# A change to a kernel

A Trainium2 kernel in raw Bass. Each change is traced through the code before it is run; then its result is given, and at the end why.

## The inputs

From the reference program:

~~~python
kernel_name = 'mk_adj_resnorm_d1_adj_r2_649efa'
_drawn_inputs = setup_inputs
def setup_inputs(seed: int=0):
    np.random.seed(seed)
    _w = jnp.asarray
    def _rec_inputs():
        import jax
        import jax.numpy as jnp
        _gk = jax.random.key(seed)
        x = -0.000929 + 1 * jax.random.normal(jax.random.fold_in(_gk, 1), (8192, 128), jnp.float32)
        _w = (1.0 + jnp.arange(8192, dtype=jnp.float32)) ** (-0.5)
        _w = _w / _w.mean()
        _pij = jnp.clip(0.00195312 * _w[:, None] * _w[None, :], 0.0, 1.0)
        _a = jax.random.uniform(jax.random.fold_in(_gk, 2), (8192, 8192)) < _pij
        _af = _a.astype(jnp.float32)
        adj = _af
        return (x, adj)
    x, adj = _rec_inputs()
    def _L0_gnn_setup():
        import jax, jax.numpy as jnp
        import numpy as np
        N, IN_DIM, OUT_DIM, HEADS = (2048, 128, 128, 4)
        D_K = OUT_DIM // HEADS
        NEG_SLOPE = 0.2
        key = jax.random.key(seed)
        k1, k2, k3, k4, k5 = jax.random.split(key, 5)
        H = jax.random.normal(k1, (N, IN_DIM), dtype=jnp.float32)
        A = jax.random.randint(k2, (N, N), 0, 2).astype(jnp.float32)
        W = jax.random.normal(k3, (OUT_DIM, IN_DIM), dtype=jnp.float32) * (1.0 / np.sqrt(IN_DIM))
        a_l = jax.random.normal(k4, (HEADS, D_K), dtype=jnp.float32) * 0.1
        a_r = jax.random.normal(k5, (HEADS, D_K), dtype=jnp.float32) * 0.1
        return {'H': H, 'A': A, 'W': W, 'a_l': a_l, 'a_r': a_r}
    _L0_gnn_all = _L0_gnn_setup()
    _L0_gnn_in = {k: v for k, v in _L0_gnn_all.items() if k in ('W', 'a_l', 'a_r')}
    del _L0_gnn_all
    return {'x': x, 'adj': adj, 'L0_gnn_W': _L0_gnn_in['W'], 'L0_gnn_a_l': _L0_gnn_in['a_l'], 'L0_gnn_a_r': _L0_gnn_in['a_r']}
def setup_inputs(seed=0):
    import zlib
    import numpy as np
    out = dict(_drawn_inputs(seed))
    spreads = {}
    factors = {}
    for name, (base, spread) in spreads.items():
        noise = np.random.default_rng([zlib.crc32(name.encode()), seed]).standard_normal(out[name].shape)
        drawn = base * np.exp(spread * noise) if base else spread * noise
        out[name] = jnp.asarray(drawn.astype(out[name].dtype))
    for name, factor in factors.items():
        out[name] = (out[name] * factor).astype(out[name].dtype)
    return out
~~~

## The kernel

This version passes the check below. Parts that the changes do not touch are left out, as marked.

~~~python
import numpy as np
import concourse.bass as bass
from concourse import mybir
from contextlib import ExitStack
def gat_kernel(nc, x, adj, W, a_l, a_r, out):
    fp32, bf16, fp8, i16, i32 = mybir.dt.float32, mybir.dt.bfloat16, mybir.dt.float8e4, mybir.dt.int16, mybir.dt.int32
    ALU, ACT, AX = mybir.AluOpType, mybir.ActivationFunctionType, mybir.AxisListType
    P = 128
    N, D = x.shape
    H, DK = a_l.shape
    SLOPE, EPS = 0.2, 1e-5
    NT = N // P
    SUB = 8
    HALF = SUB * P
    CHUNK = 2 * HALF
    NC = N // CHUNK
    JC = 2 * SUB
    STEPS = NT // 2
    BITS = 4
    QUADS = NT // BITS
    E = DK + 1
    S3 = 3 * E
    VW = 2 * S3
    WH = H * DK + 2 * H
    XG = NT // 4
    G = 8
    NG = NT // G
    EVERY_STEPS = STEPS // NG
    BIG = 2.0 ** 100
    BIT_VALUE = [2.0 ** -6, 2.0 ** -5, 2.0 ** -3, 2.0]
    FACTOR = [0.125 / v for v in BIT_VALUE]
    UNITS = [[(0, half, 2 * pair + u) for u in range(2)] for half in range(2) for pair in range(2)]
    UNITS += [[(c, u, h) for u in range(2)] for c in range(1, NC) for h in range(H)]
    PASSES = len(UNITS)
    JUST_MADE = 2
    Q = PASSES * STEPS
    WHERE = [(w, s) for w in range(PASSES) for s in range(STEPS)]
    def narrow(w):
        return UNITS[w][0][2] != UNITS[w][1][2]
    BLOCKS = [(0, half, m) for half in range(2) for m in range(QUADS)] + [(c, half, m) for c in range(1, NC) for m in range(QUADS) for half in range(2)]
    NB = len(BLOCKS)
# ... lines 42 to 56 stand in the diff
        return [(i, u) for i in range(2) for u in range(2)] if narrow(w) else [(i, None) for i in range(2)]
    def on_vector(q):
        w, s = WHERE[q]
# ... lines 60 to 77 stand in the diff
    IN_BANK = [PB] * (FIRST_BANKS + 1) + [PB - 1] * 3
    BANKS = len(IN_BANK)
    START = [sum(IN_BANK[:b]) for b in range(BANKS)]
    PLACE = [(b, k) for b in range(BANKS) for k in range(IN_BANK[b])]
    assert len(PLACE) == ITEMS
    ctx = ExitStack()
    with ctx:
        def sb(name, shape, dt):
            return ctx.enter_context(nc.sbuf_tensor(name, shape, dt))
        def sem(name):
            return ctx.enter_context(nc.semaphore(name))
# ... lines 89 to 94 left out
        cmask = sb("cmask", [P, CR, 2, 2, HALF], fp8)
        vring = sb("vring", [P, VR, 2, 2 * VW], bf16)
        rtab = sb("rtab", [P, NT, 2 * H], fp32)
        uu = sb("uu", [P, NC, 2, H, JC], fp32)
        identf = sb("identf", [P, P], fp32)
# ... lines 100 to 107 left out
        acc = sb("acc", [P, ITEMS, E], fp32)
# ... lines 109 to 111 left out
        wgt = sb("wgt", [P, ITEMS], fp32)
        st = sb("st", [P, JC, 6], fp32)
        mv = sb("mv", [P, JC, 2], fp32)
        epsc = sb("epsc", [P, 2 * JC], fp32)
        vrs = sb("vrs", [P, JC], fp32)
        nmr = sb("nmr", [P, JC], fp32)
# ... lines 118 to 121 left out
        pm = late[:, 0:ITEMS * DK].rearrange("p (i d) -> p i d", d=DK)
        ov, em = (late[:, (2 + k) * JC * DK:(3 + k) * JC * DK].rearrange("p (i d) -> p i d", d=DK) for k in range(2))
        zz = late[:, 4 * JC * DK:4 * JC * DK + JC * D].rearrange("p (j d) -> p j d", d=D)
# ... lines 125 to 131 left out
        lcols = small[:, 0:NT * H].rearrange("p (c n) -> p c n", c=NC)
        lrw = small[:, NT * H:2 * NT * H].rearrange("p (c h j) -> p c h j", h=H, j=JC)
        tl = small[:, 2 * NT * H:3 * NT * H].rearrange("p (c h j) -> p c h j", h=H, j=JC)
        um = small[:, 3 * NT * H:5 * NT * H].rearrange("p (b c n) -> p b c n", b=2, c=NC)
        dr = small[:, 5 * NT * H:6 * NT * H].rearrange("p (t h) -> p t h", h=H)
# ... lines 137 to 150 stand in the diff
        rmax1_done, rmax_done, rtab_done, dr_done = sem("rmax1_done"), sem("rmax_done"), sem("rtab_done"), sem("dr_done")
        vv_done, tl_done, um_done, uu_done = sem("vv_done"), sem("tl_done"), sem("um_done"), sem("uu_done")
        v_prod, v_hi, v_rest, v_mid, v_lo = (sem(s) for s in ("v_prod", "v_hi", "v_rest", "v_mid", "v_lo"))
        v_out = [sem(f"v_out{k}") for k in range(VS)]
        a_loaded = [sem("a_loaded0"), sem("a_loaded1")]
        tr_done, evac_done, pack_made, diag_done = sem("tr_done"), sem("evac_done"), sem("pack_made"), sem("diag_done")
        v_in = [sem(f"v_in{k}") for k in range(VR)]
        lrow_in, cmp_act, cmp_dve = [sem("lrow_in0"), sem("lrow_in1")], sem("cmp_act"), sem("cmp_dve")
        b_ready, c_ready, half_done, mm_done, bank_free = (sem(s) for s in ("b_ready", "c_ready", "half_done", "mm_done", "bank_free"))
# ... lines 160 to 165 stand in the diff
                eng.wait_ge(s, value)
        def rows_of(c, half):
            return slice(c * CHUNK + half * HALF, c * CHUNK + (half + 1) * HALF)
# ... lines 169 to 176 stand in the diff
                for part in parts:
                    rows = adj[rows_of(c, half), m * BITS * P:(m + 1) * BITS * P][part * HALF // 2:(part + 1) * HALF // 2]
                    sp.dma_start(abuf[:, n % 2, part * SUB // 2:(part + 1) * SUB // 2],
                                 rows.rearrange("(j p) m -> p j m", p=P)).then_inc(a_loaded[n % 2], 16)
            def store_l(c):
                sp.wait_ge(l_copied, c + 1)
                sp.dma_start(l_dram[c].rearrange("h j p -> (h j) p"), l_t[0:H * JC, c]).then_inc(l_stored, 16)
            def load_lrow(w):
                if w >= 2:
                    sp.wait_ge(cmp_act, (w - 1) * STEPS)
                    sp.wait_ge(cmp_dve, ON_VECTOR[(w - 1) * STEPS])
                c, half, h = UNITS[w][0]
                if narrow(w):
                    src = l_dram[c:c + 1, h:h + 2, half * SUB:(half + 1) * SUB].rearrange("o u j n -> o u (j n)").to_broadcast([P, 2, HALF])
                    sp.dma_start(lrow[:, w % 2], src).then_inc(lrow_in[w % 2], 16)
                else:
                    src = l_dram[c:c + 1, h].rearrange("o j n -> o (j n)").to_broadcast([P, CHUNK])
                    sp.dma_start(lrow[:, w % 2].rearrange("p u n -> p (u n)"), src).then_inc(lrow_in[w % 2], 16)
# ... lines 195 to 206 left out
            def store_v(n):
                h, g = 2 * (n // NG), n % NG
                sp.wait_ge(v_lo, n + 1)
                sp.dma_start(v_dram[h:h + 2, :, G * g:G * g + G].rearrange("u q t w -> q u (t w)"),
                             vt[:, n % VS].rearrange("q u t b e -> q u (t b e)")).then_inc(v_out[n % VS], 16)
            def as_bytes(rows, c, half, s):
                return rows[rows_of(c, half), :].rearrange("(j s w) d -> s w j d", s=2, w=P // 2)[s]
            def load_xr(c, half):
                for s in range(2):
                    sp.dma_start(zz[s::2, half * SUB:(half + 1) * SUB], as_bytes(x, c, half, s)).then_inc(xr_in, 16)
            def store_y(c, half, rows_done):
                sp.wait_ge(y_ready, rows_done)
                for s in range(2):
                    sp.dma_start(as_bytes(out, c, half, s), zz[s::2, half * SUB:(half + 1) * SUB]).then_inc(y_stored, 16)
            sp.dma_start(w_nat[:, :], W[:, :]).then_inc(w_in, 16)
            sp.dma_start(acol[:, 0:1], a_l.rearrange("h (k o) -> (h k) o", o=1)).then_inc(a_in, 16)
# ... lines 223 to 233 stand in the diff
            loaded, turned = 2, AHEAD
            for q in range(Q):
                w, s = WHERE[q]
                while loaded < NB and loaded - 1 <= turned:
                    load_block(loaded)
# ... lines 239 to 253 left out
                if w % 4 == 0 and w > 0:
                    c = w // 4
                    if s == 24:
                        for half in range(2):
                            if (c - 1, half) != (0, 0):
                                store_y(c - 1, half, ROWS_DONE[c + 1])
                    if s == 28:
                        sp.wait_ge(y_stored, 32 * 2 * c)
# ... lines 262 to 269 stand in the diff
            pe.wait_ge(consts, 1)
            pe.wait_ge(w_in, 16)
            nc.tensor.transpose(psum[:, BANKS - 1, 0:P], w_nat[:, :], identf[:, :]).then_inc(w_tr, 1)
            pe.wait_ge(ablk_done, 1)
# ... lines 274 to 283 stand in the diff
                wait(pe, wh_copied, 2 * (g - 1))
                wait(pe, lc_done, g - 1)
                for j in range(4):
                    last = nc.tensor.matmul(psum[:, 2 + 2 * (g % 2) + j // 2, (j % 2) * WH:(j % 2 + 1) * WH], x_t[:, g % 2, j], w_t[:, :],
                                            start=(j % 2 == 0), stop=True, skip_group_check=True)
# ... lines 289 to 298 stand in the diff
                pe.wait_ge(a_loaded[n % 2], 32 * (n // 2 + 1))
                wait(pe, evac_done, n)
                for k in range(BITS):
                    for j in range(SUB):
                        block_hi = abuf[:, n % 2, j, k * P:(k + 1) * P].bitcast(bf16)[:, 1::2]
                        last = nc.tensor.matmul(trp[:, j * P // 2:(j + 1) * P // 2], block_hi, pack[:, k], start=(k == 0 and j == 0), stop=True,
                                                skip_group_check=True)
                last.then_inc(tr_done, 1)
            for g in range(XG + 1):
                if g < XG:
                    turn_x(g)
                if g > 0:
# ... lines 311 to 324 stand in the diff
                def product(mask, u, j, b, values):
                    bank, at = PLACE[(b * 2 + u) * SUB + j]
                    opening = s == 0 and bank not in opened
                    if opening:
                        opened.add(bank)
                        wait(pe, bank_free, BANKS * (w - 1) + bank + 1)
# ... lines 331 to 342 left out
                else:
                    pe.wait_ge(v_in[q % VR], 16 * ((q - JUST_MADE * STEPS) // VR + 1))
                pe.wait_ge(b_ready, q + 1)
                for i, u, j in ORDER:
                    last = product(bmask[:, q % BR, u, i], u, j, 0, values(u, i, 0))
                last.then_inc(half_done, 1)
                for n in TURNED[q]:
                    turn_block(n)
                pe.wait_ge(c_ready, q + 1)
                for i, u, j in ORDER:
                    last = product(cmask[:, q % CR, u, i], u, j, 1, values(u, i, 1))
# ... lines 354 to 360 stand in the diff
        def _(act):
            def copy_wh(g):
                act.wait_ge(lc_done, g + 1)
                if g == 0:
                    act.wait_ge(ones_set, 4)
                for b in range(2):
                    at = G * (g // 2) + g % 2 + 4 * b
# ... lines 368 to 377 stand in the diff
                if c == 0 and half == 1:
                    act.wait_ge(uu_done, 2)
                    act.wait_ge(v_prod, NG + 1)
                if c == 1:
                    act.wait_ge(v_prod, JUST_MADE * NG)
                if c > 1:
                    act.wait_ge(c_ready, last_reader(c - 2, half, m) + 1)
                nc.scalar.copy(acache[:, c % 2, half, m].bitcast(i16), trp[:, :]).then_inc(evac_done, 1)
            def part(n, e, src, done):
                nc.scalar.copy(vt[:, n % VS].rearrange("p u t b e -> p (u t b) e")[:, :, e:e + E], src).then_inc(done, 1)
            def highest(n):
                act.wait_ge(v_prod, n + 1)
                if n >= VS:
                    act.wait_ge(v_out[n % VS], 16 * (n // VS))
                    act.wait_ge(mm_done, EVERY_STEPS * (n - VS + 1))
                part(n, 0, vf, v_hi)
            def middle(n):
                act.wait_ge(v_rest, n + 1)
                part(n, E, vr, v_mid)
            def compare(q):
# ... lines 398 to 405 stand in the diff
                for i, u in todo[:len(todo) - on_vector(q)]:
                    h = UNITS[w][u or 0][2]
                    if narrow(w):
                        to, rows = bmask[:, q % BR, u, i], lrow[:, w % 2, u]
                    else:
                        to, rows = bmask[:, q % BR, :, i], lrow[:, w % 2]
                    last = nc.scalar.activation(to, rows, ACT.Relu, bias=rtab[:, 2 * s + i, H + h:H + h + 1], scale=BIG, saturate=False)
# ... lines 413 to 438 stand in the diff
                w, s = WHERE[q]
                if q + AH < Q:
                    compare(q + AH)
# ... lines 442 to 444 left out
                if q == 2:
                    act.wait_ge(um_done, 1)
                    for b in range(2):
                        nc.scalar.activation(uu[:, :, b].rearrange("p c h j -> p c (h j)"), um[:, b], ACT.Exp).then_inc(uu_done, 1)
                if q % EVERY_STEPS == 1 and q // EVERY_STEPS + 1 < JUST_MADE * NG:
                    middle(q // EVERY_STEPS + 1)
                if q % EVERY_STEPS == 3 and q // EVERY_STEPS + 2 < JUST_MADE * NG:
                    highest(q // EVERY_STEPS + 2)
                if s == 5 and w > 0:
                    elu_exp(w - 1)
                for e, (done, js) in enumerate(FINISHED):
# ... lines 456 to 462 stand in the diff
            dve.wait_ge(a_in, 32)
            for h in range(H):
                last = nc.vector.tensor_copy(ablk[h * DK:(h + 1) * DK, h:h + H + 1:H], acol[h * DK:(h + 1) * DK, :])
            last.then_inc(ablk_done, 1)
            dve.wait_ge(w_tr, 1)
            nc.vector.tensor_copy(w_t[:, 0:H * DK], psum[:, BANKS - 1, 0:P]).then_inc(wt_done, 1)
            dve.wait_ge(wa_done, 1)
            nc.vector.tensor_copy(w_t[:, H * DK:WH], psum[:, BANKS - 2, 0:2 * H]).then_inc(wt_done, 1)
            dve.wait_ge(consts, 1)
            dve.wait_ge(fac_set, 2 * BITS)
            def make_pack(k):
                for s in range(2):
                    rows = slice(64 * s, 64 * s + 64)
                    nc.vector.tensor_scalar(pack[rows, k], identf[rows, rows], float(8 << k << 8 * s), None, ALU.mult)
                    last = nc.vector.tensor_scalar(diag[rows, k], identf[rows, rows], float(8 << k << 8 * s), None, ALU.mult)
                if k == BITS - 1:
                    last.then_inc(pack_made, 1)
            def copy_x(g):
# ... lines 481 to 483 left out
                nc.vector.tensor_tensor(x_t[:, g % 2], psum[:, g % 2, :].rearrange("p (t n) -> p t n", n=P), by_tile, ALU.mult).then_inc(x_copied, 1)
            def copy_scores(g):
# ... lines 486 to 489 left out
                to = sc.rearrange("p (g b t i) w -> p g i b t w", b=2, t=2, i=2)[:, g // 2, g % 2]
                nc.vector.tensor_tensor(to, both[:, :, :, H * DK:WH], by_tile.to_broadcast([P, 2, 2, 2 * H]), ALU.mult).then_inc(sc_done, 1)
                cols = lcols[:, g // 4].rearrange("p (h g b t) -> p g b t h", g=4, b=2, t=2)[:, g % 4]
                nc.vector.tensor_tensor(cols, both[:, :, :, H * DK:H * DK + H], by_tile.to_broadcast([P, 2, 2, H]), ALU.mult).then_inc(lc_done, 1)
            def copy_l(c):
# ... lines 495 to 500 stand in the diff
                if g > 0:
# ... lines 502 to 525 stand in the diff
                v5 = vf.rearrange("p (u t b) e -> p u t b e", u=2, b=2)
                for b in range(2):
                    vb = vv[:, G * g:G * g + G, h:h + 2, b].rearrange("p t (u o) -> p u t o", o=1).to_broadcast([P, 2, G, E])
                    last = nc.vector.tensor_tensor(v5[:, :, :, b], w4, vb, ALU.mult)
                last.then_inc(v_prod, 1)
            def rest(n):
                dst = vt[:, n % VS].rearrange("p u t b e -> p (u t b) e")
                dve.wait_ge(v_hi, n + 1)
                wait(dve, v_mid, n)
                wait(dve, v_lo, n)
                nc.vector.tensor_tensor(vr, vf, dst[:, :, 0:E], ALU.subtract).then_inc(v_rest, 1)
            def lowest(n):
                dst = vt[:, n % VS].rearrange("p u t b e -> p (u t b) e")
# ... lines 539 to 545 stand in the diff
                tl_c = tl.rearrange("p c h j -> p c (h j)")
                nc.vector.tensor_scalar(um[:, 0], tl_c, 1.0 - SLOPE, 0.0, ALU.mult, ALU.min)
                nc.vector.tensor_scalar(um[:, 1], tl_c, SLOPE - 1.0, 0.0, ALU.mult, ALU.min).then_inc(um_done, 1)
            def words(ap):
                return ap.bitcast(i32)
            def adj_words(q):
                w, s = WHERE[q]
                c, half, _ = UNITS[w][0]
# ... lines 554 to 560 left out
            def add_diagonal(c, k):
                half, m = k // 2, 4 * c + k
                dve.wait_ge(evac_done, BLOCK_NO[c, half, m] + 1)
                loops = words(acache[:, c % 2, half, m, k % 2 * 4 * P:(k % 2 + 1) * 4 * P])
                nc.vector.tensor_tensor(loops, loops, words(diag.rearrange("p k w -> p (k w)")), ALU.bitwise_or).then_inc(diag_done, 1)
            def compare(q):
                w, s = WHERE[q]
                if s == 0:
                    dve.wait_ge(lrow_in[w % 2], 16 * (w // 2 + 1))
                n = on_vector(q)
                if n == 0:
                    return
                wait(dve, half_done, q - BR + 1)
                wait(dve, c_ready, q - BR + 1)
                todo = compares(w)
                for i, u in todo[len(todo) - n:]:
                    h = UNITS[w][u or 0][2]
                    if narrow(w):
                        to, rows = bmask[:, q % BR, u, i], lrow[:, w % 2, u]
                    else:
                        to, rows = bmask[:, q % BR, :, i], lrow[:, w % 2]
                    last = nc.vector.tensor_scalar(to, rows, rtab[:, 2 * s + i, h:h + 1], None, ALU.is_ge, saturate=False)
                last.then_inc(cmp_dve, 1)
            def bit_of(q):
# ... lines 585 to 592 stand in the diff
                nc.vector.scalar_tensor_tensor(m, adj_words(q), bit_of(q), m, ALU.bitwise_and, ALU.bitwise_and).then_inc(b_ready, 1)
            def mask_c(q):
                dve.wait_ge(b_ready, q + 1)
                wait(dve, mm_done, q - CR + 1)
                nc.vector.scalar_tensor_tensor(mask_words(cmask[:, q % CR]), adj_words(q), bit_of(q), mask_words(bmask[:, q % BR]),
                                               ALU.bitwise_and, ALU.bitwise_xor).then_inc(c_ready, 1)
# ... lines 599 to 610 left out
            def weights(w, part):
                c, half, h = UNITS[w][0]
# ... lines 613 to 618 left out
                if part == 0:
                    dve.wait_ge(bank_free, BANKS * (w + 1))
                    if w == 0:
                        dve.wait_ge(uu_done, 2)
                    nc.vector.tensor_tensor(by_unit(dn[:, :]), by_unit(acc[:, :, DK]), u_w, ALU.mult).then_inc(dn_step, 1)
                if part == 1:
                    dve.wait_ge(dn_step, 4 * w + 1)
                    nc.vector.tensor_tensor(den[:, :], dn[:, 0:ITEMS // 2], dn[:, ITEMS // 2:ITEMS], ALU.add).then_inc(dn_step, 1)
                if part == 2:
                    dve.wait_ge(dn_step, 4 * w + 2)
                    nc.vector.reciprocal(rden[:, :], den[:, :]).then_inc(dn_step, 1)
                if part == 3:
# ... lines 631 to 667 stand in the diff
                    last.then_inc(st_done, 1)
            def moments(e):
                dve.wait_ge(st_done, e + 1)
                for j in FINISHED[e][1]:
                    last = nc.vector.bn_aggr(mv[:, j], st[:, j])
                last.then_inc(mv_ready, 1)
            def mean_part(e):
                js = FINISHED[e][1]
                dve.wait_ge(vrs_done, e + 1)
# ... lines 677 to 691 stand in the diff
                    weights(w - 1, 2)
                if s == 3 and w > 0:
# ... lines 694 to 702 stand in the diff
                    rest(q // EVERY_STEPS + 1)
                if q % EVERY_STEPS == 2:
                    if q // EVERY_STEPS + 1 < JUST_MADE * NG:
                        lowest(q // EVERY_STEPS + 1)
                    if q // EVERY_STEPS + 2 < JUST_MADE * NG:
# ... lines 708 to 711 left out
                if w == 1 and s in (12, 14):
                    add_diagonal(0, 2 + (s - 12) // 2)
# ... lines 714 to 720 stand in the diff
                if s == 2 and w > 0:
                    weights(w - 1, 3)
                if s == 3 and w > 0:
                    add_halves(w - 1)
# ... lines 725 to 728 left out
                for e, (done, js) in enumerate(FINISHED):
                    if w == done + 1:
# ... lines 731 to 735 left out
                        if s == 12:
                            mean_part(e)
            w = PASSES - 1
            take_first_sums(w)
# ... lines 740 to 754 stand in the diff
            nc.gpsimd.memset(identf[:, :], 0.0).then_inc(consts_zero, 1)
            pool.wait_ge(consts_zero, 2)
            nc.gpsimd.affine_select(out=identf[:, :], in_=identf[:, :], compare_op=ALU.not_equal, fill=1.0, base=0,
# ... lines 758 to 761 left out
            for k in range(BITS):
                for i in range(2):
                    column = wh[:, 2 * k + i::G].rearrange("p g (h e) -> p g h e", e=E)[:, :, :, DK]
                    last = nc.gpsimd.memset(column, FACTOR[k])
                last.then_inc(ones_set, 1)
            pool.wait_ge(rmax1_done, 1)
            nc.gpsimd.partition_all_reduce(rmax[:, :], rmax1[:, :], P, bass.bass_isa.ReduceOp.max).then_inc(rmax_done, 1)
# ... lines 769 to 775 stand in the diff
_INS = ['x', 'adj', 'L0_gnn_W', 'L0_gnn_a_l', 'L0_gnn_a_r']
_OUTS = [((8192, 128), 'float32')]
# ... lines 778 to 795 left out
~~~

## The check

Each version is built for the chip and then run in the instruction-level simulator with its race detector on. The run must end, and the outputs must be finite and agree with the reference within bounds. A version can fail by a data race, a semaphore race, a deadlock, NaN or inf, wrong values, a read of memory that it has not written, or a refusal by the build. The simulator fills memory that was never written with NaN and refuses most reads of bytes that still belong to an earlier tile. The race detector takes semaphore waits and drains, with what follows from them, as order. Queue order serves between TensorE's matmuls and transposes, except in the row-tile case below; on another engine it does not order a compute instruction's write after an earlier compute instruction's read, whatever the distance. It also counts as data races, when nothing orders them, two engines on one PSUM bank and 32-partition quadrant, reads included; two matmuls from different row tiles of one tiling mode into one bank and quadrant; and two Pool instructions in which different Q7 cores both read or both write the same 16 partitions, the cores being counted from each operand's start partition. A wait on an engine's compute instruction covers its earlier compute instructions. Most reads of SBUF or PSUM bytes last written under another tensor's name are refused, padding included.

## Change 1, to the kernel above

~~~diff
--- before.py
+++ after.py
@@ -42,15 +42,14 @@
     BLOCK_NO = {b: n for n, b in enumerate(BLOCKS)}
     AHEAD = 2
     FIRST_TURNS = {0: 2, 1: 3, 2: 4, 4: 5, 6: 6, 7: 7, 9: 8, 11: 9, 13: 10, 15: 11, 17: 12, 19: 13, 21: 14, 23: 15}
+    LATER_TURNS = [STEPS + n * 12 // 5 for n in range(3 * QUADS)] + [148 + n * 39 // 10 for n in range(NB - 4 * QUADS)]
     def turned_at(q):
         if q < STEPS:
             return [FIRST_TURNS[q]] if q in FIRST_TURNS else []
-        if q < 4 * STEPS:
-            return [] if q % 2 else [QUADS + (q - STEPS) // 2]
-        n = 4 * QUADS + (q - 4 * STEPS) // 4
-        return [n] if q % 4 == 1 and n < NB else []
+        return [n for n in range(QUADS, NB) if LATER_TURNS[n - QUADS] == q]
     TURNED = [turned_at(q) for q in range(Q)]
     assert [n for t in TURNED for n in t] == list(range(AHEAD, NB))
+    DIAGONALS = [(c, k // 2, 4 * c + k) for c in range(NC) for k in range(4)]
     def last_reader(c, half, m):
         return max(w * STEPS + 2 * EVERY_STEPS * (m // 2) // 2 + EVERY_STEPS - 1 for w in range(PASSES) if (c, half) in [u[:2] for u in UNITS[w]])
     def compares(w):
@@ -60,18 +59,20 @@
         if s % 4 == 3:
             return 0
         if w == 0:
-            return 2 if s % 2 == 0 else 1
+            return 0 if s < 2 else 2 if s % 2 == 0 and s % 8 != 6 else 1
         if w == 1:
             return 0 if s < 6 else (2 if s % 3 == 0 else 1)
         if narrow(w):
-            return 0 if s < 5 else 2
-        return 0 if s < 6 or s in (13, 22, 30) or (w % 4 == 0 and s in (8, 9, 10)) else 1
+            return 0 if s < 5 else 1 if s % 5 == 0 else 2
+        return 0 if s < 6 or s in (10, 17, 22, 29) or (w % 4 == 0 and s in (8, 9)) else 1
     ON_VECTOR = [0]
     for q in range(Q):
         ON_VECTOR.append(ON_VECTOR[q] + (on_vector(q) > 0))
-    FINISHED = [(1, range(0, SUB)), (3, range(SUB, JC))] + [(4 * c + 3, range(JC)) for c in range(1, NC)]
+    FINISHED = [(1, range(0, SUB)), (3, range(SUB, JC))] + [(4 * c + 3, range(JC)) for c in range(1, NC - 1)]
+    FINISHED += [(PASSES - 1, range(0, SUB)), (PASSES - 1, range(SUB, JC))]
+    HALVES = [slice(0, SUB), slice(SUB, JC)]
     ROWS_DONE = [sum(len(js) for _, js in FINISHED[:e]) for e in range(len(FINISHED) + 1)]
-    BR, CR, VR, VS, AH = 6, 3, 4, 3, 3
+    BR, CR, VR, VS, XS, AH = 6, 3, 4, 3, 6, 3
     ITEMS = 4 * SUB
     PB = 512 // S3
     FIRST_BANKS = ITEMS // 2 // PB
@@ -137,14 +138,14 @@
         sc = small[:, 6 * NT * H:8 * NT * H].rearrange("p (t w) -> p t w", w=2 * H)
         l_t = small[:, 8 * NT * H:10 * NT * H].rearrange("p (c n) -> p c n", n=P)
         assert 10 * NT * H <= WHOLE - NT * H * E - QUADS * HALF // 4
-        xs = cmask.rearrange("p s u i n -> p (s u i n)").bitcast(fp32)[:, 0:4 * 4 * P].rearrange("p (s j d) -> p s j d", s=4, d=P)
+        xs = cmask.rearrange("p s u i n -> p (s u i n)").bitcast(fp32).rearrange("p (s j d) -> p s j d", s=XS, d=P)
         x_t = bmask[:, BR - 1].rearrange("p u i n -> p (u i n)").bitcast(fp32).rearrange("p (s t n) -> p s t n", s=2, n=P)
         psum = ctx.enter_context(nc.psum_tensor("psum", [P, BANKS, 512], fp32))
         trp = ctx.enter_context(nc.psum_tensor("trp", [P, HALF // 2], fp32))
         consts_zero, consts, w_in, a_in = sem("consts_zero"), sem("consts"), sem("w_in"), sem("a_in")
         fac_set, ones_set = sem("fac_set"), sem("ones_set")
         w_tr, ablk_done, wa_done, wt_done = (sem(s) for s in ("w_tr", "ablk_done", "wa_done", "wt_done"))
-        x_in = [sem(f"x_in{s}") for s in range(4)]
+        x_in = [sem(f"x_in{s}") for s in range(XS)]
         x_tr, x_copied, wh_done, wh_copied = sem("x_tr"), sem("x_copied"), sem("wh_done"), sem("wh_copied")
         sc_done, lc_done = sem("sc_done"), sem("lc_done")
         l_tr, l_copied, l_stored, l_back, lrw_done = sem("l_tr"), sem("l_copied"), sem("l_stored"), sem("l_back"), sem("lrw_done")
@@ -160,6 +161,7 @@
         dn_step, pm_done, ov_done, mn_done, em_done = (sem(s) for s in ("dn_step", "pm_done", "ov_done", "mn_done", "em_done"))
         xr_in, z_done, o_done, st_done, mv_ready = (sem(s) for s in ("xr_in", "z_done", "o_done", "st_done", "mv_ready"))
         var_done, vrs_done, nmr_done, y_ready, y_stored = (sem(s) for s in ("var_done", "vrs_done", "nmr_done", "y_ready", "y_stored"))
+        last_rows = sem("last_rows")
         block = ctx.enter_context(nc.Block())
         def wait(eng, s, value):
             if not (isinstance(value, int) and value <= 0):
@@ -169,8 +171,8 @@
         @block.sync
         def _(sp):
             def load_x(g):
-                wait(sp, x_tr, g - 3)
-                sp.dma_start(xs[:, g % 4], x[g * 4 * P:(g + 1) * 4 * P, :].rearrange("(j p) d -> p j d", p=P)).then_inc(x_in[g % 4], 16)
+                wait(sp, x_tr, g - XS + 1)
+                sp.dma_start(xs[:, g % XS], x[g * 4 * P:(g + 1) * 4 * P, :].rearrange("(j p) d -> p j d", p=P)).then_inc(x_in[g % XS], 16)
             def load_block(n, parts=range(2)):
                 c, half, m = BLOCKS[n]
                 wait(sp, tr_done, n - 1)
@@ -223,11 +225,14 @@
             sp.dma_start(acol[:, 1:2], a_r.rearrange("h (k o) -> (h k) o", o=1)).then_inc(a_in, 16)
             for g in range(XG):
                 load_x(g)
-                if g in (5, 8, 11, 14):
-                    load_block((g - 5) // 6, [(g - 5) // 3 % 2])
-            store_l(0)
-            sp.wait_ge(l_stored, 16)
-            load_lrow(0)
+                if g in (8, 11, 14, 15):
+                    k = (8, 11, 14, 15).index(g)
+                    load_block(k // 2, [k % 2])
+                if g == 11:
+                    store_l(0)
+                if g == 13:
+                    sp.wait_ge(l_stored, 16)
+                    load_lrow(0)
             load_xr(0, 0)
             for c in range(1, NC):
                 store_l(c)
@@ -262,8 +267,9 @@
                         for half in range(2):
                             load_xr(c, half)
             assert loaded == NB
-            for half in range(2):
-                store_y(NC - 1, half, ROWS_DONE[-1])
+            store_y(NC - 1, 0, ROWS_DONE[-2])
+            sp.wait_ge(last_rows, SUB)
+            store_y(NC - 1, 1, ROWS_DONE[-2])
             sp.wait_ge(y_stored, 32 * 2 * NC)
         @block.tensor
         def _(pe):
@@ -274,10 +280,10 @@
             nc.tensor.matmul(psum[:, BANKS - 2, 0:2 * H], w_nat[:, :], ablk[:, :], start=True, stop=True).then_inc(wa_done, 1)
             pe.wait_ge(wt_done, 2)
             def turn_x(g):
-                pe.wait_ge(x_in[g % 4], 16 * (g // 4 + 1))
+                pe.wait_ge(x_in[g % XS], 16 * (g // XS + 1))
                 wait(pe, x_copied, g - 1)
                 for j in range(4):
-                    last = nc.tensor.transpose(psum[:, g % 2, j * P:(j + 1) * P], xs[:, g % 4, j], identf[:, :])
+                    last = nc.tensor.transpose(psum[:, g % 2, j * P:(j + 1) * P], xs[:, g % XS, j], identf[:, :])
                 last.then_inc(x_tr, 1)
             def project(g):
                 pe.wait_ge(x_copied, g + 1)
@@ -289,10 +295,9 @@
                 last.then_inc(wh_done, 1)
             def turn_l(c):
                 pe.wait_ge(lc_done, 4 * (c + 1))
-                wait(pe, lrw_done, c)
+                wait(pe, l_copied, c)
                 nc.tensor.transpose(psum[0:H * JC, BANKS - 1, 0:P], lcols[:, c], identf[:, :]).then_inc(l_tr, 1)
             def turn_l_back(c):
-                pe.wait_ge(l_copied, c + 1)
                 nc.tensor.transpose(psum[:, BANKS - 1, P + c * H * JC:P + (c + 1) * H * JC], l_t[0:H * JC, c],
                                     identf[0:H * JC, 0:H * JC]).then_inc(l_back, 1)
             def turn_block(n):
@@ -311,14 +316,13 @@
                     project(g - 1)
                 if g > 4 and g % 4 == 1:
                     turn_l(g // 4 - 1)
-                if g > 4 and g % 4 == 2:
-                    turn_l_back(g // 4 - 1)
-                if g == 13:
-                    pe.wait_ge(pack_made, 1)
-                    turn_block(0)
+            pe.wait_ge(pack_made, 1)
+            turn_block(0)
+            turn_l(NC - 1)
             turn_block(1)
-            turn_l(NC - 1)
-            turn_l_back(NC - 1)
+            pe.wait_ge(l_copied, NC)
+            for c in range(NC):
+                turn_l_back(c)
             def step(q):
                 w, s = WHERE[q]
                 opened = set()
@@ -354,7 +358,7 @@
                 last.then_inc(mm_done, 1)
             pe.wait_ge(wh_copied, 2 * XG)
             pe.wait_ge(lc_done, XG)
-            pe.wait_ge(lrw_done, NC)
+            pe.wait_ge(lrw_done, 1)
             for q in range(Q):
                 step(q)
         @block.scalar
@@ -368,10 +372,9 @@
                     both = psum[:, 2 + 2 * (g % 2) + b, 0:2 * WH].rearrange("p (t w) -> p t w", w=WH)[:, :, 0:H * DK]
                     nc.scalar.copy(wh[:, at:at + 3:2].rearrange("p t (h e) -> p t h e", e=E)[:, :, :, 0:DK],
                                    both.rearrange("p t (h d) -> p t h d", d=DK)).then_inc(wh_copied, 1)
-            def copy_l(c):
-                act.wait_ge(l_back, c + 1)
-                nc.scalar.copy(lrw[:, c].rearrange("p h j -> p (h j)"),
-                               psum[:, BANKS - 1, P + c * H * JC:P + (c + 1) * H * JC]).then_inc(lrw_done, 1)
+            def copy_l():
+                act.wait_ge(l_back, NC)
+                nc.scalar.copy(lrw.rearrange("p c h j -> p (c h j)"), psum[:, BANKS - 1, P:P + NC * H * JC]).then_inc(lrw_done, 1)
             def evacuate(n):
                 c, half, m = BLOCKS[n]
                 act.wait_ge(tr_done, n + 1)
@@ -398,8 +401,8 @@
                 w, s = WHERE[q]
                 if s == 0:
                     act.wait_ge(lrow_in[w % 2], 16 * (w // 2 + 1))
-                if q == 0:
-                    act.wait_ge(rtab_done, 1)
+                if q in (0, EVERY_STEPS):
+                    act.wait_ge(rtab_done, 1 if q == 0 else 2)
                 wait(act, half_done, q - BR + 1)
                 wait(act, c_ready, q - BR + 1)
                 todo = compares(w)
@@ -413,26 +416,25 @@
                 last.then_inc(cmp_act, 1)
             def elu_exp(w):
                 act.wait_ge(mn_done, w + 1)
-                nc.scalar.activation(em[:, :, :], em[:, :, :], ACT.Exp).then_inc(em_done, 1)
+                rows = slice(0, JC) if w < PASSES - 1 else HALVES[w - (PASSES - 1)]
+                nc.scalar.activation(em[:, rows], em[:, rows], ACT.Exp).then_inc(em_done, 1)
             def normalise(e, js):
                 act.wait_ge(nmr_done, e + 1)
                 for j in js:
                     nc.scalar.activation(zz[:, j], zz[:, j], ACT.Identity, bias=nmr[:, j:j + 1], scale=vrs[:, j:j + 1]).then_inc(y_ready, 1)
             for g in range(XG):
                 copy_wh(g)
-                if g > 4 and g % 4 == 2:
-                    copy_l(g // 4 - 1)
                 if g == 13:
-                    evacuate(0)
+                    compare(0)
             act.wait_ge(dr_done, 1)
             for b, scale in enumerate((1.0, SLOPE)):
                 nc.scalar.activation(vv[:, :, :, b], dr[:, :, :], ACT.Exp, scale=scale).then_inc(vv_done, 1)
-            copy_l(NC - 1)
+            evacuate(0)
             evacuate(1)
-            compare(0)
             highest(0)
+            copy_l()
+            middle(0)
             compare(1)
-            middle(0)
             compare(2)
             highest(1)
             for q in range(Q):
@@ -456,7 +458,8 @@
                     if w == done + 1 and 13 <= s < 13 + len(js) // 2:
                         normalise(e, js[2 * (s - 13):2 * (s - 13) + 2])
             elu_exp(PASSES - 1)
-            normalise(len(FINISHED) - 1, FINISHED[-1][1])
+            elu_exp(PASSES)
+            normalise(len(FINISHED) - 2, FINISHED[-2][1])
         @block.vector
         def _(dve):
             dve.wait_ge(consts_zero, 1)
@@ -495,6 +498,11 @@
                 dve.wait_ge(l_tr, c + 1)
                 nc.vector.tensor_copy(l_t[0:H * JC, c].rearrange("p (w s) -> p s w", s=2),
                                       psum[0:H * JC, BANKS - 1, 0:P].rearrange("p (s w) -> p s w", s=2)).then_inc(l_copied, 1)
+            def make_rtab(first, last):
+                dve.wait_ge(sc_done, XG if last == NT else 2)
+                r = sc[:, first:last, H:2 * H]
+                nc.vector.tensor_scalar(rtab[:, first:last, 0:H], r, -1.0, None, ALU.mult)
+                nc.vector.tensor_scalar(rtab[:, first:last, H:2 * H], r, BIG, None, ALU.mult).then_inc(rtab_done, 1)
             for g in range(XG + 1):
                 if g < XG:
                     copy_x(g)
@@ -502,24 +510,27 @@
                     copy_scores(g - 1)
                 if g > 4 and g % 4 == 1:
                     copy_l(g // 4 - 1)
+                if g == 2:
+                    make_rtab(0, G)
+                if g == 9:
+                    nc.vector.memset(epsc[:, 0:JC], EPS)
+                    nc.vector.memset(epsc[:, JC:2 * JC], -0.5)
                 if g % 2 == 1 and g < 2 * BITS:
                     make_pack(g // 2)
             dve.wait_ge(sc_done, XG)
             r_all = sc[:, :, H:2 * H]
             nc.vector.tensor_reduce(rmax1[:, :], r_all.rearrange("p t h -> p h t"), AX.X, ALU.max).then_inc(rmax1_done, 1)
-            nc.vector.tensor_scalar(rtab[:, :, 0:H], r_all, -1.0, None, ALU.mult)
-            nc.vector.tensor_scalar(rtab[:, :, H:2 * H], r_all, BIG, None, ALU.mult).then_inc(rtab_done, 1)
-            copy_l(NC - 1)
+            make_rtab(G, NT)
             dve.wait_ge(rmax_done, 1)
             r_top = rmax.rearrange("p (o h) -> p o h", o=1).to_broadcast([P, NT, H])
             nc.vector.tensor_tensor(dr[:, :, :], r_all, r_top, ALU.subtract).then_inc(dr_done, 1)
-            nc.vector.memset(epsc[:, 0:JC], EPS)
-            nc.vector.memset(epsc[:, JC:2 * JC], -0.5)
+            copy_l(NC - 1)
             def weigh(n):
                 h, g = 2 * (n // NG), n % NG
                 if n == 0:
-                    dve.wait_ge(wh_copied, 2 * XG)
                     dve.wait_ge(vv_done, 2)
+                if n < NG:
+                    dve.wait_ge(wh_copied, 4 * (g + 1))
                 wait(dve, v_rest, n)
                 wait(dve, v_hi, n)
                 w4 = wh[:, G * g:G * g + G, h * E:(h + 2) * E].rearrange("p t (u e) -> p u t e", e=E)
@@ -539,7 +550,7 @@
                 dve.wait_ge(v_mid, n + 1)
                 nc.vector.tensor_tensor(dst[:, :, 2 * E:S3], vr, dst[:, :, E:2 * E], ALU.subtract).then_inc(v_lo, 1)
             def make_uu_exponents():
-                dve.wait_ge(lrw_done, NC)
+                dve.wait_ge(lrw_done, 1)
                 top = rmax.rearrange("p (o h q) -> p o h q", o=1, q=1).to_broadcast([P, NC, H, JC])
                 nc.vector.tensor_tensor(tl, lrw, top, ALU.add).then_inc(tl_done, 1)
                 dve.wait_ge(tl_done, 1)
@@ -585,8 +596,14 @@
                 return (8 << WHERE[q][1] % BITS) * 0x01010101
             def mask_b(q):
                 w, s = WHERE[q]
-                for c, half, _ in UNITS[w]:
-                    dve.wait_ge(evac_done, BLOCK_NO[c, half, 2 * (s // EVERY_STEPS) + 1] + 1)
+                if s % EVERY_STEPS == 0:
+                    for c, half, _ in UNITS[w]:
+                        dve.wait_ge(evac_done, BLOCK_NO[c, half, 2 * (s // EVERY_STEPS) + 1] + 1)
+                if w in (0, 2) or w % 4 == 0:
+                    own = [(c, half, 2 * (s // EVERY_STEPS) + i) for c, half, _ in UNITS[w] for i in range(2)]
+                    loops = [DIAGONALS.index(b) for b in own if b in DIAGONALS]
+                    if loops:
+                        dve.wait_ge(diag_done, max(loops) + 1)
                 dve.wait_ge(cmp_act, q + 1)
                 wait(dve, cmp_dve, ON_VECTOR[q + 1])
                 m = mask_words(bmask[:, q % BR])
@@ -631,37 +648,48 @@
                     dve.wait_ge(dn_step, 4 * w + 3)
                     both = rden.rearrange("p (o u j) -> p o u j", o=1, j=SUB).to_broadcast([P, 2, 2, SUB])
                     nc.vector.tensor_tensor(by_unit(wgt[:, :]), u_w, both, ALU.mult).then_inc(dn_step, 1)
-            def weigh_sums(w):
-                dve.wait_ge(dn_step, 4 * w + 4)
-                nc.vector.tensor_tensor(pm[:, :], acc[:, :, 0:DK], wgt.rearrange("p (i o) -> p i o", o=1).to_broadcast([P, ITEMS, DK]),
-                                        ALU.mult).then_inc(pm_done, 1)
-            def add_halves(w):
-                dve.wait_ge(pm_done, w + 1)
-                nc.vector.tensor_tensor(ov[:, :], pm[:, 0:JC], pm[:, JC:ITEMS], ALU.add).then_inc(ov_done, 1)
-            def lower(w):
-                dve.wait_ge(ov_done, w + 1)
+            def rows_of_unit(u):
+                return slice(0, JC) if u is None else HALVES[u]
+            def weigh_sums(w, u=None):
+                if u is None:
+                    dve.wait_ge(dn_step, 4 * w + 4)
+                    nc.vector.tensor_tensor(pm[:, :], acc[:, :, 0:DK], wgt.rearrange("p (i o) -> p i o", o=1).to_broadcast([P, ITEMS, DK]),
+                                            ALU.mult).then_inc(pm_done, 1)
+                else:
+                    dve.wait_ge(dn_step, 4 * w + 4)
+                    to = pm.rearrange("p (b j) d -> p b j d", b=2)[:, :, HALVES[u]]
+                    sums = acc.rearrange("p (b j) e -> p b j e", b=2)[:, :, HALVES[u], 0:DK]
+                    by = wgt.rearrange("p (b j o) -> p b j o", b=2, o=1)[:, :, HALVES[u]].to_broadcast([P, 2, SUB, DK])
+                    nc.vector.tensor_tensor(to, sums, by, ALU.mult).then_inc(pm_done, 1)
+            def add_halves(w, u=None):
+                dve.wait_ge(pm_done, w + 1 + (u or 0))
+                rows = rows_of_unit(u)
+                nc.vector.tensor_tensor(ov[:, rows], pm[:, 0:JC][:, rows], pm[:, JC:ITEMS][:, rows], ALU.add).then_inc(ov_done, 1)
+            def lower(w, u=None):
+                dve.wait_ge(ov_done, w + 1 + (u or 0))
                 wait(dve, o_done, w)
-                nc.vector.tensor_scalar(em[:, :], ov[:, :], 0.0, None, ALU.min).then_inc(mn_done, 1)
-            def mine(w, ap):
+                rows = rows_of_unit(u)
+                nc.vector.tensor_scalar(em[:, rows], ov[:, rows], 0.0, None, ALU.min).then_inc(mn_done, 1)
+            def mine(w, ap, u):
                 c, half, h = UNITS[w][0]
                 if narrow(w):
-                    return [(zz[:, half * SUB:(half + 1) * SUB, (h + u) * DK:(h + u + 1) * DK], ap[:, u * SUB:(u + 1) * SUB]) for u in range(2)]
-                return [(zz[:, :, h * DK:(h + 1) * DK], ap[:, :])]
-            def residual(w):
-                dve.wait_ge(ov_done, w + 1)
+                    return [(zz[:, half * SUB:(half + 1) * SUB, (h + k) * DK:(h + k + 1) * DK], ap[:, k * SUB:(k + 1) * SUB]) for k in range(2)]
+                return [(zz[:, rows_of_unit(u), h * DK:(h + 1) * DK], ap[:, rows_of_unit(u)])]
+            def residual(w, u=None):
+                dve.wait_ge(ov_done, w + 1 + (u or 0))
                 dve.wait_ge(xr_in, 32 * (1 if w < 2 else 2 if w < 4 else 2 * (w // 4) + 2))
-                for z, o in mine(w, ov):
+                for z, o in mine(w, ov, u):
                     last = nc.vector.scalar_tensor_tensor(z, o, 0.0, z, ALU.max, ALU.add)
                 last.then_inc(z_done, 1)
-            def add_exp(w):
-                dve.wait_ge(em_done, w + 1)
-                dve.wait_ge(z_done, w + 1)
-                for z, e in mine(w, em):
+            def add_exp(w, u=None):
+                dve.wait_ge(em_done, w + 1 + (u or 0))
+                dve.wait_ge(z_done, w + 1 + (u or 0))
+                for z, e in mine(w, em, u):
                     last = nc.vector.scalar_tensor_tensor(z, e, -1.0, z, ALU.add, ALU.add)
                 last.then_inc(o_done, 1)
             def statistics(e, js):
                 w, every = FINISHED[e]
-                dve.wait_ge(o_done, w + 1)
+                dve.wait_ge(o_done, w + 1 + (e == len(FINISHED) - 1))
                 for j in js:
                     last = nc.vector.bn_stats(st[:, j], zz[:, j])
                 if js[-1] == every[-1]:
@@ -677,15 +705,19 @@
                 nc.vector.scalar_tensor_tensor(nmr[:, js[0]:js[-1] + 1], mv[:, js[0]:js[-1] + 1, 0], -1.0, vrs[:, js[0]:js[-1] + 1],
                                                ALU.mult, ALU.mult).then_inc(nmr_done, 1)
             weigh(0)
-            rest(0)
             add_diagonal(0, 0)
             add_diagonal(0, 1)
+            rest(0)
             compare(0)
+            mask_b(0)
             lowest(0)
+            compare(1)
+            mask_c(0)
             weigh(1)
             for q in range(Q):
                 w, s = WHERE[q]
-                mask_b(q)
+                if q + 1 < Q:
+                    mask_b(q + 1)
                 if s == 1 and w > 0:
                     weights(w - 1, 0)
                 if s == 2 and w > 0:
@@ -694,9 +726,10 @@
                     weigh_sums(w - 1)
                 if s == 4 and w > 0:
                     lower(w - 1)
-                if q + 1 < Q:
-                    compare(q + 1)
-                mask_c(q)
+                if q + 2 < Q:
+                    compare(q + 2)
+                if q > 0:
+                    mask_c(q)
                 if q == 1:
                     make_uu_exponents()
                 if q % EVERY_STEPS == 0 and q // EVERY_STEPS + 1 < JUST_MADE * NG:
@@ -714,7 +747,7 @@
                 if w > 0 and w % 4 == 0:
                     c = w // 4
                     for k in range(4):
-                        if s == 8 * c - 7 + 2 * (k // 2) + k % 2:
+                        if s == 8 * c - 3 + k + 2 * (k // 2):
                             add_diagonal(c, k)
                 if s == 1 and w > 0:
                     weights(w - 1, 1)
@@ -740,15 +773,26 @@
             take_last_sums(w)
             for part in range(4):
                 weights(w, part)
-            weigh_sums(w)
-            add_halves(w)
-            lower(w)
-            residual(w)
-            add_exp(w)
-            e = len(FINISHED) - 1
+            e = len(FINISHED) - 2
+            weigh_sums(w, 0)
+            add_halves(w, 0)
+            lower(w, 0)
+            weigh_sums(w, 1)
+            residual(w, 0)
+            add_halves(w, 1)
+            add_exp(w, 0)
+            lower(w, 1)
             statistics(e, FINISHED[e][1])
+            residual(w, 1)
             moments(e)
+            add_exp(w, 1)
+            statistics(e + 1, FINISHED[e + 1][1])
+            moments(e + 1)
             mean_part(e)
+            mean_part(e + 1)
+            dve.wait_ge(nmr_done, e + 2)
+            for j in FINISHED[e + 1][1]:
+                nc.vector.tensor_scalar(zz[:, j], zz[:, j], vrs[:, j:j + 1], nmr[:, j:j + 1], ALU.mult, ALU.add).then_inc(last_rows, 1)
         @block.gpsimd
         def _(pool):
             nc.gpsimd.memset(ablk[:, :], 0.0).then_inc(consts_zero, 1)
@@ -769,7 +813,7 @@
             for e, (done, js) in enumerate(FINISHED):
                 mine = vrs[:, js[0]:js[-1] + 1]
                 pool.wait_ge(mv_ready, e + 1)
-                wait(pool, y_ready, ROWS_DONE[e])
+                wait(pool, y_ready, ROWS_DONE[e - (e == len(FINISHED) - 1)])
                 nc.gpsimd.tensor_tensor(mine, mv[:, js[0]:js[-1] + 1, 1], epsc[:, 0:len(js)], ALU.add).then_inc(var_done, 1)
                 pool.wait_ge(var_done, e + 1)
                 nc.gpsimd.tensor_tensor(mine, mine, epsc[:, JC:JC + len(js)], ALU.pow).then_inc(vrs_done, 1)
~~~

### Trace

1. Hunks in order.
   - LATER_TURNS replaces the later turn schedule, and DIAGONALS is new.
   - on_vector has new splits. FINISHED splits the last pass. XS=6.
   - xs covers all of cmask, and x_in has 6 semaphores. last_rows is new.
   - SP reorders its loads and its final stores.
   - PE moves turn_l, turn_l_back and the block turns. lrw_done now counts to 1.
   - ACT has a merged copy_l, compare(0) at g==13 and a halved elu_exp.
   - DVE splits make_rtab, moves the epsc memsets, and weigh waits per group.
   - mask_b runs one step ahead and compare two. Diagonals shift.
   - The tail works in halves. Pool changes its last y_ready wait.

2. xs size. cmask is 3·2·2·1024 = 12288 bytes, or 3072 fp32, and 6·4·128 = 3072. It fits exactly and stays under one tensor name. load_x(g) waits `x_tr, g - XS + 1`: for g=6 this is 1, so slot 0 has been read. PE waits 16·(g//6+1); g=15 gives 48 on x_in[3], the third load there. Is the early mask_c(0) a hazard against xs reads? DVE consumed every x_tr in copy_x before the prologue, so those reads are finished.

3. SP start. Blocks 0 and 1 get parts 0,1 at g = 8,11 and 14,15, 32 counts each. store_l(0) at g==11 needs l_copied 1, produced at DVE g=5. load_lrow(0) follows `l_stored, 16`. ACT compare(0) at g==13 needs lrow_in[0]; SP reaches that load with x_tr 8, before PE needs anything from ACT g=14. No cycle appears.

4. First rtab part. copy_scores(g) fills group g//2 with i=g%2, so tiles 0..7 need g=0,1. At g==2 copy_scores(1) has just been issued and sc_done 2 is waited. Steps 0..3 read tiles 0..7. ACT waits rtab_done 2 at compare(4), tiles 8 onward. DVE's own reads of rtab follow vv_done, which descends from dr_done, a DVE instruction later than both rtab parts.

5. l path. turn_l(c) waits l_copied c, so DVE has left bank 6 columns 0:128. The four turn_l_back write 128..383 after l_copied 4. Clearing the written bits leaves earlier columns' data alone, as the Trainium skill's PSUM page says, and each transpose only overwrites. ACT copies after l_back 4. PE enters step 0 after lrw_done 1, so bank 6 is not shared. The later tl read waits lrw_done 1.

6. Prologue deadlock question.
   - PE: turn_block(0), turn_l(3), turn_block(1) (evac_done 1), four backs.
   - ACT: vv, evacuate(0), evacuate(1), highest(0), copy_l, middle(0), compare(1), compare(2), highest(1).
   - DVE: dr, copy_l(3), weigh(0), two diagonals, rest(0), mask_b(0), lowest(0), mask_c(0), weigh(1).
   - rest needs highest(0), middle needs rest, and lowest needs middle. mask_b(0) needs cmp_act 1 from g==13 and on_vector(0)=0. highest(1) needs weigh(1). The chain is acyclic.

7. weigh(n), n<8: group g's tiles come from copy_wh(2g), copy_wh(2g+1), two increments each, hence 4(g+1). By n=7 that is 32, covering n≥8. The ones column is ordered by ACT's ones_set wait.

8. Steady state. Iteration q runs mask_b(q+1), compare(q+2), mask_c(q). mask_b(q+1) needs cmp_act q+2, which ACT issues at its step q-2, and cmp_dve ON_VECTOR[q+2], whose compare was issued at iteration q-1. compare(q+2) waits half_done and c_ready q-3, and mask_c(q-1) already gave q. mask_c(q) waits mm_done q-2. Slot reuse in bmask is closed by those waits and by the same waits on ACT. x_t in slot 5 was read by project(15) before compare(5). on_vector stays below the number of compares, so cmp_act increments every step; s%4==3 still returns 0 first, so bit 0x40 is never taken from an fp8 1.0.

9. Turn schedule. There are 48+64 = 112 entries for blocks 16..127, strictly rising: 32..144, then 148..393.
   - c=0 half 1 is needed from q=64+4k and turned at about 34+4.8k; k=7 gives 68 against 92.
   - c=1, k=7: 144 against 156.
   - c=2: 268 against 284.
   - c=3: 393 against 412.
   - First pass: block 3 turns at step 1, needed by mask_b(4) in iteration 3; block 15 turns at 23, needed in iteration 27.

   ACT's evacuate call site is left out; a delay of a step or two would still fit. Evacuating c=3 waits c_ready for w=7 readers, well past by q=272.

10. The evac wait only at s%4==0: later steps of the group read the same blocks on the same engine after that wait. Diagonals for c=1 come at s=5,6,9,10. m=4,5 are read at s=8 (mask_b issued in iteration 7) with diag_done 6; m=6,7 at s=12 with 8. c=3: s=21,22,25,26 against iterations 23 and 27, and block (3,1,15) turns at 393 before 410. c=0 k=2,3 run at q=44,46, against turns 36 and 39. Passes 1 and 3 reuse blocks already waited for.

11. Tail counts. FINISHED has six entries, ROWS_DONE = 0,8,16,32,48,56,64. weigh_sums(15,0) gives pm_done 16, half 1 gives 17. Could weigh_sums(15,1) race with add_halves(15,0)'s read of pm? The rows differ, and lower(15,0) waited ov_done 16 besides. ov_done, mn_done, em_done, z_done and o_done each reach 17 in matching order. em rows 8:16 were last read before o_done 15. elu_exp(16) selects HALVES[1]. xr_in 256 equals 8 loads of 32.

12. Tail normalise. ACT does rows 0..7 after nmr_done 5, raising y_ready to 56. DVE waits nmr_done 6, and its in-place writes of zz follow bn_stats reads through st_done 6. vrs is covered by vrs_done 6, both pointer scalars are fp32, and zz·vrs+nmr equals the ACT form. last_rows reaches 8. Pool e=5 waits y_ready 48, since vrs[8:16] was last read by ACT for entry 3; requiring 56 is unnecessary because entry 4 reads other columns. SP stores wait 56 and 8.

13. epsc is written at g==9; Pool reads it after mv_ready, a later DVE instruction. The new 4-dimensional operands are [128,2,8,32] in SBUF, a legal shape of three free dimensions. Semaphores grow by three. Whether any left-out view lies on cmask slot 2 is not visible.

14. No printed line gives a fault. The riskiest new access is DVE's in-place write of zz[:, 8:16], closed by `dve.wait_ge(st_done, e + 1)` and `dve.wait_ge(nmr_done, e + 2)`. Next is mask_b one step ahead on fresh diagonals, closed by `dve.wait_ge(diag_done, max(loops) + 1)`. The forecast is a pass.

Verdict before the run: it passes the check (chance of passing: 84 in 100).

### Result

The version passed the check. It also gave the right result on a Trainium2 chip.

## Why change 1 passed

A near version deadlocked:

~~~text
DeadlockException: Deadlock detected!
simulate(): machine quiescent with 41 timeline(s) still parked — deadlock:
  core 0 I-1265: parked on SemWait { wait: SyncWait { sync_type: semaphore, id: 160, ant_name: Some("mm_done"), wait_mode: sem_ge_imm, wait_value: Some(406), wait_reg: None }, receive_overhead_ns: 0 }
  core 0 I-33296: parked on SemWait { wait: SyncWait { sync_type: semaphore, id: 158, ant_name: Some("c_ready"), wait_mode: sem_ge_imm, wait_value: Some(406), wait_reg: None }, receive_overhead_ns: 29 }
~~~

From that version to this one:

~~~diff
--- before.py
+++ after.py
@@ -43,5 +43,5 @@
     AHEAD = 2
     FIRST_TURNS = {0: 2, 1: 3, 2: 4, 4: 5, 6: 6, 7: 7, 9: 8, 11: 9, 13: 10, 15: 11, 17: 12, 19: 13, 21: 14, 23: 15}
-    LATER_TURNS = [STEPS + n * 12 // 5 for n in range(3 * QUADS)] + [148 + n * 41 // 10 for n in range(NB - 4 * QUADS)]
+    LATER_TURNS = [STEPS + n * 12 // 5 for n in range(3 * QUADS)] + [148 + n * 39 // 10 for n in range(NB - 4 * QUADS)]
     def turned_at(q):
         if q < STEPS:
@@ -748,5 +748,5 @@
                     c = w // 4
                     for k in range(4):
-                        if s == 8 * c - 7 + k:
+                        if s == 8 * c - 3 + k + 2 * (k // 2):
                             add_diagonal(c, k)
                 if s == 1 and w > 0:
~~~

In the near version the tightest place is the last diagonal. `add_diagonal(3, 3)` waits evac_done 128, the evacuation of block (3, 1, 15), number 127, which PE turns inside its own step loop.

In the near version `148 + n * 41 // 10` with n = 63 gives 406, so PE turns it in step 406. `s == 8 * c - 7 + k` gives s = 20, so DVE waits for it in iteration 404, after mask_c(404) raised c_ready to 405. PE step 405 waits c_ready 406, which only mask_c(405) in DVE iteration 405 raises. PE therefore never reaches step 406.

The message shows that c_ready 406 wait. The mm_done 406 wait is likely a follower, since step 405 never completes; its code is not printed.

Here `148 + n * 39 // 10` turns the block at 393, and `s == 8 * c - 3 + k + 2 * (k // 2)` puts the diagonal at s = 26, iteration 410, where c_ready is already 411. mask_b(412), its first reader, comes in iteration 411. By these counts either edit alone breaks the cycle (not run). The deciding rule comes from the code: DVE must not wait on a block turned at a PE step whose masks it has yet to make.

The trace in hindsight. The forecast was right. Step 10 decided it: "block (3,1,15) turns at 393 before 410" recounts exactly, and is the margin that the near version lacked. Step 9's end figures, 144, 268 and 393, recount as well. It rested on a guess about ACT's left-out evacuate call, "a delay of a step or two would still fit"; the pass settles that doubt for this schedule in the simulator, and the chip run gave the right result. Step 13 left open which views lie on cmask slot 2; no violation was reported. Step 14 ranked the zz write first and the diagonals second, naming the diag_done wait instead of the turn schedule as the closing line.

To carry over. When a change moves block turns or the consumer's waits between two engines in step loops, compute for each block the producer's step and the consumer's iteration, the last block above all, and check that the consumer has already released every step up to the turn.
